# A change to a kernel

A Trainium2 kernel in raw Bass. Each change is traced through the code before it is run; then its result is given, and at the end why.

## The inputs

From the reference program:

~~~python
kernel_name = 'mk_seq_postln_d1_jaxref_r8_1b7d3c'
_drawn_inputs = setup_inputs
def setup_inputs(seed: int=0):
    np.random.seed(seed)
    _w = jnp.asarray
    def _L0_attn_setup():
        import jax, jax.numpy as jnp
        import numpy as np
        H, P, N, DM = (32, 64, 64, 128)
        DI = H * P
        TH = H * (N // 2)
        DPROJ = 2 * DI + 2 * N + H + TH + H
        def _rms(x, w, eps=1e-05):
            return x * jax.lax.rsqrt(jnp.mean(x * x, -1, keepdims=True) + eps) * w
        key = jax.random.key(seed)
        ks = jax.random.split(key, 5)
        return {'u': jax.random.normal(ks[0], (2, 256, DM), jnp.float32), 'in_proj_w': jax.random.normal(ks[1], (DPROJ, DM), jnp.float32) * (1.0 / np.sqrt(DM)), 'dt_bias': jax.random.normal(ks[2], (H,), jnp.float32), 'A_log': jnp.log(jax.random.uniform(ks[3], (H,), jnp.float32, 1.0, 16.0)), 'D': jnp.ones((H,), jnp.float32), 'B_norm_w': jnp.ones((N,), jnp.float32), 'C_norm_w': jnp.ones((N,), jnp.float32), 'B_bias': jnp.ones((H, N), jnp.float32), 'C_bias': jnp.ones((H, N), jnp.float32), 'norm_w': jnp.ones((DI,), jnp.float32), 'out_proj_w': jax.random.normal(ks[4], (DM, DI), jnp.float32) * (1.0 / np.sqrt(DI))}
    _L0_attn_in = _L0_attn_setup()
    def _L0_ffn_setup():
        import jax, jax.numpy as jnp
        import numpy as np
        TOP_K = 2
        CAP_FACTOR = 1.25
        MIN_CAPACITY = 4
        key = jax.random.key(seed)
        k1, k2, k3, k4 = jax.random.split(key, 4)
        B, T, C, E = (8, 256, 128, 8)
        x = jax.random.normal(k1, (B, T, C), dtype=jnp.float32)
        w_g = jax.random.normal(k2, (E, C), dtype=jnp.float32) * 0.02
        c_fc = jax.random.normal(k3, (E, C, 4 * C), dtype=jnp.float32) * 0.02
        c_proj = jax.random.normal(k4, (E, 4 * C, C), dtype=jnp.float32) * 0.02
        return {'x': x, 'w_g': w_g, 'c_fc': c_fc, 'c_proj': c_proj}
    _L0_ffn_in = _L0_ffn_setup()
    _d = {'L0_attn_u': _L0_attn_in['u'], 'L0_attn_in_proj_w': _L0_attn_in['in_proj_w'], 'L0_attn_dt_bias': _L0_attn_in['dt_bias'], 'L0_attn_A_log': _L0_attn_in['A_log'], 'L0_attn_D': _L0_attn_in['D'], 'L0_attn_B_norm_w': _L0_attn_in['B_norm_w'], 'L0_attn_C_norm_w': _L0_attn_in['C_norm_w'], 'L0_attn_B_bias': _L0_attn_in['B_bias'], 'L0_attn_C_bias': _L0_attn_in['C_bias'], 'L0_attn_norm_w': _L0_attn_in['norm_w'], 'L0_attn_out_proj_w': _L0_attn_in['out_proj_w'], 'L0_ffn_w_g': _L0_ffn_in['w_g'], 'L0_ffn_c_fc': _L0_ffn_in['c_fc'], 'L0_ffn_c_proj': _L0_ffn_in['c_proj']}
    _x0 = _d['L0_attn_u']
    _d['L0_attn_u'] = jax.random.normal(jax.random.fold_in(jax.random.key(seed), 1), (8, 256, 128), dtype=_x0.dtype)
    del _x0
    return _d
def setup_inputs(seed=0):
    import zlib
    import numpy as np
    out = dict(_drawn_inputs(seed))
    spreads = {'L0_attn_D': (1.0, 0.6),
     'L0_attn_B_norm_w': (1.0, 0.6),
     'L0_attn_C_norm_w': (1.0, 0.6),
     'L0_attn_B_bias': (1.0, 0.6),
     'L0_attn_C_bias': (1.0, 0.6),
     'L0_attn_norm_w': (1.0, 0.2)}
    factors = {'L0_ffn_w_g': 3.229, 'L0_ffn_c_fc': 3.105, 'L0_ffn_c_proj': 2.85}
    for name, (base, spread) in spreads.items():
        noise = np.random.default_rng([zlib.crc32(name.encode()), seed]).standard_normal(out[name].shape)
        drawn = base * np.exp(spread * noise) if base else spread * noise
        out[name] = jnp.asarray(drawn.astype(out[name].dtype))
    for name, factor in factors.items():
        out[name] = (out[name] * factor).astype(out[name].dtype)
    return out
~~~

## The kernel

This version passes the check below. Parts that the changes do not touch are left out, as marked.

~~~python
from contextlib import ExitStack
import concourse.bass as bass
import numpy as np
from concourse import mybir
F32 = mybir.dt.float32
BF16 = mybir.dt.bfloat16
U32 = mybir.dt.uint32
ALU = mybir.AluOpType
ACT = mybir.ActivationFunctionType
AX = mybir.AxisListType
BATCH, L, DM = 8, 256, 128
H, P, N = 32, 64, 64
DI = H * P
NH = N // 2
TOK = BATCH * L
TP = 128
NT = TOK // TP
TB = L // TP
EXP, TOPK, FF = 8, 2, 4 * DM
CAP = max(4, int(1.25 * TOK * TOPK / EXP))
EPS = 1e-5
HALVES = 2
HU = H // HALVES
PU = HU // 2
UNITS = BATCH * HALVES
DU = HU * P
W_S = L + TP
CR = 3 * HU
CN = 64
ROUND = float(1.5 * 2 ** 23)
TWO_PI = float(np.nextafter(np.float32(2 * np.pi), np.float32(0)))
HALF_PI = float(np.float32(np.pi / 2))
NEG = -1e30
def sbuf(nc, stack, name, shape, dt=F32):
    return stack.enter_context(nc.sbuf_tensor(name, shape, dt))
def semaphores(nc, stack, names):
    return {n: stack.enter_context(nc.semaphore(n)) for n in names.split()}
def setup_phase(nc, ins, keep, dram):
    CHUNKS = 4
    TC = TOK // CHUNKS
    st = ExitStack()
    with st:
        uT = sbuf(nc, st, "su_uT", [128, TOK + 1])
# ... lines 44 to 77 left out
        ps = [st.enter_context(nc.psum_tensor(f"su_ps{i}", [128, 512], F32)) for i in range(6)]
        pb = [st.enter_context(nc.psum_tensor(f"su_pb{i}", [128, 1024], BF16)) for i in range(2)]
# ... lines 80 to 85 left out
        RW = 2 * N + 4 * H
# ... lines 87 to 124 left out
        def _(pool):
            done = [0]
            def alone(ins_):
                done[0] += 1
                ins_.then_inc(s["su_set"], 1)
                pool.wait_ge(s["su_set"], done[0])
            P_ = nc.gpsimd
            alone(P_.memset(uT[:, TOK:TOK + 1], 0.0))
            alone(P_.memset(uni[:], 1.0))
            alone(P_.memset(ones[:], 1.0))
            alone(P_.memset(cs[:], 0.0))
            alone(P_.memset(bcp[N:128], 0.0))
            alone(P_.memset(keep["LS"][0:64], 1.0))
            alone(P_.memset(keep["half_pi"][:], HALF_PI))
            pool.wait_ge(s["su_small"], 16 * 8)
            P_.tensor_tensor(bcp[0:N], bbT[0:N], bcT[0:N], ALU.mult).then_inc(s["su_bcp"], 1)
            pool.wait_ge(s["su_bcp"], 1)
            for i in range(2):
                alone(P_.memset(keep["rh"][i][0:64], 0.0))
            pool.wait_ge(s["su_wbias"], 16)
            for k in (1, 3):
                for q in (0, 64):
                    alone(P_.tensor_scalar(keep["bias"][q:q + NH, k, :], keep["bias"][q:q + NH, k, :], -1.0, None, ALU.mult))
            pool.wait_ge(s["su_sg"], 2)
            pool.wait_ge(s["su_ln"], 2)
            P_.tensor_tensor(gam[:], sg[:, :, 0, :], dt2[:, :, 0, :], ALU.mult).then_inc(s["su_gam"], 1)
            P_.tensor_tensor(sg[:, :, 1, :], sg[:, :, 1, :], dt2[:, :, 1, :], ALU.mult).then_inc(s["su_gam"], 1)
            pool.wait_ge(s["su_gam"], 2)
            P_.tensor_tensor(keep["w"][:], gam[:], sg[:, :, 1, :], ALU.add).then_inc(s["su_gam"], 1)
            pool.wait_ge(s["su_nb"], 2 * NT)
            P_.tensor_tensor(cb[:], nb[:, :, 0, :], nb[:, :, 1, :], ALU.mult).then_inc(s["su_cb"], 1)
            alone(P_.memset(keep["Cr"][0:64, :, 1, :], 0.0))
            alone(P_.memset(keep["Cr"][64:128, :, 0, :], 0.0))
            pool.wait_ge(s["su_wout"], 32)
            alone(P_.tensor_tensor(keep["w_out"][:], keep["w_out"][:], keep["norm_w"][:].unsqueeze(2).to_broadcast([128, DI // 128, DM]), ALU.mult))
            pool.wait_ge(s["su_gam"], 3)
# ... lines 161 to 212 left out
        def _(act):
            A = nc.scalar
            def ones_of_heads(i):
                A.activation(keep["rh"][i][64:128], keep["hot"][64:128].unsqueeze(2).to_broadcast([64, HU, L]), ACT.Copy).then_inc(s["su_ones"], 1)
            act.wait_ge(s["su_hot"], 16)
            ones_of_heads(0)
            for p in range(0, NT // 2, 2):
                act.wait_ge(s["su_raw_ps"], p + 1)
                A.activation(raw[:, 2 * p:2 * p + 2, :].rearrange("p a c -> p (a c)"), ps[p % 4][:], ACT.Copy).then_inc(s["su_raw_act"], 1)
            act.wait_ge(s["su_raw_act"], 4)
            act.wait_ge(s["su_raw_dve"], 4)
            A.activation(sq[:].rearrange("p t k n -> p t (k n)"), raw[:, :, BC], ACT.Square).then_inc(s["su_sq"], 1)
            A.activation(sg[:, :, 0, :], raw[:, :, LAM], ACT.Sigmoid).then_inc(s["su_sg"], 1)
            A.activation(sg[:, :, 1, :], raw[:, :, LAM1], ACT.Sigmoid, scale=-1.0).then_inc(s["su_sg"], 1)
            act.wait_ge(s["su_x2"], 2)
            A.activation(ab2[:], x2[:], ACT.Abs).then_inc(s["su_abs"], 1)
            act.wait_ge(s["su_abs"], 1)
            act.wait_ge(s["su_small"], 16 * 8)
            A.activation(expa[:], alog[:], ACT.Exp).then_inc(s["su_expa"], 1)
            A.activation(ab2[:], ab2[:], ACT.Exp, scale=-1.0).then_inc(s["su_ex"], 1)
            act.wait_ge(s["su_ex"], 1)
            A.activation(ab2[:], ab2[:], ACT.Ln, bias=1.0).then_inc(s["su_ln"], 1)
            act.wait_ge(s["su_ms"], 1)
            A.activation(rs[:], nt[:], ACT.Sqrt).then_inc(s["su_rs"], 1)
            act.wait_ge(s["su_scan"], BATCH)
            A.activation(cum[:], cum[:], ACT.Copy, scale=float(1 / (2 * np.pi))).then_inc(s["su_cum"], 1)
            ones_of_heads(1)
            for q in range(4):
                t = slice(q * 512, (q + 1) * 512)
                act.wait_ge(s["su_v_ps"], q + 1)
                A.activation(vT[:, t], ps[q][:], ACT.Copy).then_inc(s["su_vT"], 1)
                A.activation(vN[:, t], ps[q][:], ACT.Copy, scale=-1.0).then_inc(s["su_vN"], 1)
            for i in range(0, 8, 2):
                decay_rows(act, lambda o, i_: A.activation(o, i_, ACT.Copy), i, s["su_ct_act"])
        @blk.vector
        def _(dve):
            chain = [0]
            def link(ins_):
                chain[0] += 1
                ins_.then_inc(s["su_dve"], 1)
                dve.wait_ge(s["su_dve"], chain[0])
            V = nc.vector
# ... lines 255 to 292 left out
            def part(k, a):
                return csv[:, a, :, :, k * HU:(k + 1) * HU]
            def heads(x, a):
                return x[:, a].rearrange("p b (f h) -> p b f h", f=HALVES)
# ... lines 297 to 326 left out
            link(V.tensor_tensor(own[:], own[:], gam[:], ALU.mult))
            link(V.tensor_tensor(own[:], own[:], dsk[:].unsqueeze(1).to_broadcast([128, NT, H]), ALU.add))
def attention_phase(nc, ins, keep, dram):
    AHEAD = 7
    RING = AHEAD + 1
    FIRST = 4
    EXPS = [[] for _ in range(HU)]
    for i in range(HU):
        EXPS[FIRST + i * (HU - FIRST) // HU].append(AHEAD + i)
    ROTATE = [[] for _ in range(HU)]
    for i in range(HU):
        ROTATE[FIRST - 1 + i * (HU - FIRST + 1) // HU].append(divmod(i, 2))
    TURN = {2 * j + 5: j for j in range(PU - 2)}
    st = ExitStack()
    with st:
        ub, cb_ = keep["u0"], keep["cum0"]
        v = sbuf(nc, st, "at_v", [128, 4, L])
        rh, Cr = keep["rh"], keep["Cr"]
        km = sbuf(nc, st, "at_km", [128, 512])
        sn = sbuf(nc, st, "at_sin", [128, 4, 512])
        co = sbuf(nc, st, "at_cos", [128, 4, 512])
        tmp = sbuf(nc, st, "at_tmp", [128, 2, 4, L])
        Br = sbuf(nc, st, "at_B", [128, PU, L])
        ex = sbuf(nc, st, "at_ex", [128, RING, W_S])
        G = sbuf(nc, st, "at_G", [128, 2, W_S])
        xw = sbuf(nc, st, "at_xw", [128, 2, TB, DU])
        xo = sbuf(nc, st, "at_xo", [128, 2, TB, DU])
        sz = sbuf(nc, st, "at_sz", [128, 2, TB, DU])
        yz = sbuf(nc, st, "at_yz", [128, TB, DU])
        yT = sbuf(nc, st, "at_yT", [128, PU, L])
        junk = sbuf(nc, st, "at_junk", [128, DU // 2], BF16)
        pp, pc, pe_ = ([st.enter_context(nc.psum_tensor(f"at_{n}{i}", [128, 512], F32)) for i in range(2)] for n in ("pp", "pc", "pe"))
        py = st.enter_context(nc.psum_tensor("at_py", [128, 512], F32))
        pt = st.enter_context(nc.psum_tensor("at_pt", [128, 512], F32))
        s = semaphores(nc, st, "c_low u_in cum_in v_in rh_in0 rh_in1 th_ps z_ps x_ps km_ok r_ok abs_ok sc_ok zc_ok silu_ok "
                               "xw_ok xs_ok xo_ok rope_ok b_ok c_ok e_ps e_ok c_ps g_ok y_ps y1_ok y2_ok t_ps t_ok sq_ok o_ps o_ok")
        blk = st.enter_context(nc.Block())
        w_theta, w_x, w_z, w_out = keep["w_theta"], keep["w_x"], keep["w_z"], keep["w_out"]
        bias, mask, identb, ident, LS = keep["bias"], keep["mask"], keep["ident_b"], keep["ident"], keep["LS"]
# ... lines 366 to 374 left out
        def _(sp):
            def load_sums(b):
                sp.dma_start(cb_[:], dram["cum"][:, bass.ds(b * L, L)]).then_inc(s["cum_in"], 16)
            def load_u(b):
                sp.dma_start(ub[:], ins["uT"][:, bass.ds(b * L, L)]).then_inc(s["u_in"], 16)
            def load_rows(b):
                for d in range(2):
                    sp.dma_start(v[d * N:(d + 1) * N], dram["v"][:, :, bass.ds(b * L, L)].rearrange("k r t -> r k t")).then_inc(s["v_in"], 16)
            def load_decays(par, b):
                for h in range(HU):
                    sp.dma_start(rh[par][h:CR:HU, h, :], dram["cT"][par, h:CR:HU, bass.ds(b * L, L)]).then_inc(s[f"rh_in{par}"], 16)
            def slot(n, par, bn, ba, bc):
                if ba is None:
                    return
                if not first(n):
                    sp.wait_ge(s["e_ps"], HU * n)
                load_decays(1 - par, ba)
                if par == 0 and bc is not None:
                    sp.wait_ge(s["th_ps"], 4 * (n + 2))
                    load_sums(bn + 1)
                    sp.wait_ge(s["z_ps"], 4 * (n + 2))
                    load_u(bn + 1)
                    sp.wait_ge(s["rope_ok"], PU * (n + 2))
                    load_rows(bn + 1)
            load_rows(0)
            load_decays(0, 0)
            slots(sp, slot)
        @blk.tensor
        def _(pe):
            def angles(a, par, b, q):
                if q == 0 and not first(b):
                    pe.wait_ge(s["cum_in"], 16 * b)
                if q >= 2:
                    pe.wait_ge(s["r_ok"], 4 * a + q - 1)
                elif not first(a):
                    pe.wait_ge(s["zc_ok"], 4 * a + q - 1)
                for k in range(2):
                    j = par * PU + 2 * q + k
                    last = nc.tensor.matmul(pp[q % 2][:, k * L:(k + 1) * L], w_theta[:, j * 128:(j + 1) * 128], cb_[:],
                                            start=True, stop=True)
                last.then_inc(s["th_ps"], 1)
            def project(a, par, b, q, w_, ready, done, before):
                tt, c = divmod(q, 2)
                if q < 2:
                    pe.wait_ge(s[before], 4 * a + q + 3)
                else:
                    pe.wait_ge(s[done], 4 * a + q - 1)
                if done == "xs_ok" and q == 0 and not first(b):
                    pe.wait_ge(s["u_in"], 16 * b)
                o = par * DU + c * 512
                nc.tensor.matmul(pp[q % 2][:], ub[:, tt * TP:(tt + 1) * TP], w_[:, o:o + 512], start=True, stop=True).then_inc(s[ready], 1)
            def decay(n, par, b, h):
                if h == 0:
# ... lines 428 to 444 left out
            def output(n, par, h):
                j, k = divmod(h, 2)
                if h == 0:
                    pe.wait_ge(s["xw_ok"], 4 * n + 4)
                pe.wait_ge(s["g_ok"], HU * n + h + 1)
                if k == 0 and not (first(n) and j == 0):
                    pe.wait_ge(s["y1_ok"], PU * n + j)
                y = py[:, 0:L].rearrange("p (a c) -> p a c", a=TB)[:, :, k * P:(k + 1) * P]
                g = G[:, h % 2]
                c = slice(h * P, (h + 1) * P)
                nc.tensor.matmul(y[:, 0], g[:, 0:TP], xw[:, par, 0, c], start=True, stop=True)
                nc.tensor.matmul(y[:, 1], g[:, TP:L], xw[:, par, 0, c], start=True, stop=False)
                nc.tensor.matmul(y[:, 1], g[:, L:W_S], xw[:, par, 1, c], start=False, stop=True).then_inc(s["y_ps"], 1)
            def turn(n, j):
                pe.wait_ge(s["y2_ok"], PU * n + j + 1)
                if j > 0:
                    pe.wait_ge(s["t_ok"], PU * n + j)
                elif not first(n):
                    pe.wait_ge(s["o_ok"], n)
                for tt in range(TB):
                    last = nc.tensor.transpose(pt[:, tt * TP:(tt + 1) * TP], yz[:, tt, j * 128:(j + 1) * 128], ident[:])
                last.then_inc(s["t_ps"], 1)
            def project_out(n, par):
                pe.wait_ge(s["t_ok"], PU * n + PU)
                for k in range(PU):
                    last = nc.tensor.matmul(pt[:, 0:L], w_out[:, par * PU + k, :], yT[:, k, :], start=(k == 0), stop=(k == PU - 1))
                last.then_inc(s["o_ps"], 1)
            def slot(n, par, bn, ba, bc):
                a, pa = n + 1, 1 - par
                for h in range(HU):
                    scores(n, h)
                    if h >= 1:
                        output(n, par, h - 1)
                    elif not first(n):
                        output(n - 1, pa, HU - 1)
                    if h < 2 and ba is not None:
                        angles(a, pa, ba, 2 + h)
                    if h >= HU - 2 and bc is not None:
                        angles(n + 2, par, bc, h - (HU - 2))
                    if not first(n):
                        if h in (1, 2):
                            turn(n - 1, PU - 3 + h)
                        if h == 4:
                            project_out(n - 1, pa)
                    if h in TURN:
                        turn(n, TURN[h])
                    for i in EXPS[h]:
                        if i < HU:
                            decay(n, par, bn, i)
                        elif ba is not None:
                            decay(a, pa, ba, i - HU)
                    if ba is not None:
                        if 5 <= h < 9:
                            project(a, pa, ba, h - 5, w_x, "x_ps", "xs_ok", "r_ok")
                        elif 9 <= h < 13:
                            project(a, pa, ba, h - 9, w_z, "z_ps", "zc_ok", "xs_ok")
            for q in range(4):
                angles(0, 0, 0, q)
            for q in range(4):
                project(0, 0, 0, q, w_x, "x_ps", "xs_ok", "r_ok")
            for q in range(4):
# ... lines 506 to 515 left out
            project_out(n, 1)
        @blk.scalar
        def _(act):
            def angles(a, q):
                act.wait_ge(s["r_ok"], 4 * a + q + 1)
                if not first(a):
                    act.wait_ge(s["rope_ok"], PU * (a - 1) + 2 * q + 2)
                nc.scalar.activation(co[:, q, :], sn[:, q, :], ACT.Abs).then_inc(s["abs_ok"], 1)
                act.wait_ge(s["abs_ok"], 4 * a + q + 1)
                nc.scalar.activation(sn[:, q, :], sn[:, q, :], ACT.Sin, scale=-TWO_PI).then_inc(s["sc_ok"], 1)
                nc.scalar.activation(co[:, q, :], co[:, q, :], ACT.Sin, scale=-TWO_PI, bias=keep["half_pi"][:, 0:1]).then_inc(s["sc_ok"], 1)
            def keep_x(a, pa, q):
                tt, c = divmod(q, 2)
                act.wait_ge(s["x_ps"], 4 * a + q + 1)
                if q == 0 and not first(a) and not (isinstance(a, int) and a == 1):
                    act.wait_ge(s["y1_ok"], PU * (a - 1))
                nc.scalar.activation(xo[:, pa, tt, c * 512:(c + 1) * 512], pp[q % 2][:], ACT.Copy).then_inc(s["xs_ok"], 1)
            def keep_z(a, pa, q):
                tt, c = divmod(q, 2)
                act.wait_ge(s["z_ps"], 4 * a + q + 1)
                if q == 0 and not first(a) and not (isinstance(a, int) and a == 1):
                    act.wait_ge(s["y2_ok"], PU * (a - 1))
                nc.scalar.activation(sz[:, pa, tt, c * 512:(c + 1) * 512], pp[q % 2][:], ACT.Copy).then_inc(s["zc_ok"], 1)
            def silu(n, par):
                act.wait_ge(s["zc_ok"], 4 * n + 4)
                for tt in range(TB):
                    nc.scalar.activation(sz[:, par, tt, :], sz[:, par, tt, :], ACT.Silu).then_inc(s["silu_ok"], 1)
            def decay(n, h):
                act.wait_ge(s["e_ps"], HU * n + h + 1)
                if not (first(n) and h < RING):
                    act.wait_ge(s["g_ok"], HU * n + h + 1 - RING)
                nc.scalar.activation(ex[:, h % RING], pe_[h % 2][:, 0:W_S], ACT.Exp).then_inc(s["e_ok"], 1)
            def turn(n, j):
                act.wait_ge(s["t_ps"], PU * n + j + 1)
                if j == 0 and not first(n):
                    act.wait_ge(s["o_ps"], n)
                nc.scalar.activation(yT[:, j, :], pt[:, 0:L], ACT.Copy).then_inc(s["t_ok"], 1)
            def squares(n, f):
                act.wait_ge(s["y2_ok"], PU * n + PU // 2 * (f + 1))
                for tt in range(TB):
                    if f or tt or not first(n):
                        act.wait_ge(s["sq_ok"], 2 * TB * n + TB * f + tt)
                    nc.scalar.activation(junk[:], yz[:, tt, f * 512:(f + 1) * 512], ACT.Square,
                                         accum_out=keep["ssq"][:, bass.ds(2 * TB * n + TB * f + tt, 1)]).then_inc(s["sq_ok"], 1)
            def slot(n, par, bn, ba, bc):
                a, pa = n + 1, 1 - par
                silu(n, par)
                for q in range(4):
                    if ba is not None:
                        angles(a, q)
                    if not first(n):
                        if q < 2:
                            turn(n - 1, PU - 2 + q)
                for h in range(FIRST, HU):
                    if h in TURN:
                        turn(n, TURN[h])
                    for i in EXPS[h]:
                        if i < HU:
                            decay(n, i)
                        elif ba is not None:
                            decay(a, i - HU)
                    if h == 6 and not first(n):
                        squares(n - 1, 1)
                    if h == 12:
                        squares(n, 0)
                    if ba is not None:
                        if 5 <= h < 9:
                            keep_x(a, pa, h - 5)
                        elif 9 <= h < 13:
                            keep_z(a, pa, h - 9)
            for q in range(4):
                angles(0, q)
            for q in range(4):
                keep_x(0, 0, q)
            for q in range(4):
# ... lines 591 to 599 left out
        def _(pool):
            def scale_x(a, pa, b, q):
                tt, c = divmod(q, 2)
                x3 = xo[:, pa, tt, c * 512:(c + 1) * 512].rearrange("p (h e) -> p h e", e=P)
                xw3 = xw[:, pa, tt, c * 512:(c + 1) * 512].rearrange("p (h e) -> p h e", e=P)
                w8, own8 = (keep[k][:, bass.ds(TB * b + tt, 1), pa * HU + c * 8:pa * HU + c * 8 + 8].rearrange("p o h -> p (o h)")
                            .unsqueeze(2).to_broadcast([128, 8, P]) for k in ("w", "own"))
                pool.wait_ge(s["xs_ok"], 4 * a + q + 1)
                if q == 0 and not first(a) and not (isinstance(a, int) and a == 1):
                    pool.wait_ge(s["y_ps"], HU * (a - 1))
                nc.gpsimd.tensor_tensor(xw3, x3, w8, ALU.mult).then_inc(s["xw_ok"], 1)
                nc.gpsimd.tensor_tensor(x3, x3, own8, ALU.mult).then_inc(s["xo_ok"], 1)
            def rotate(a, j):
                t = tmp[:, j % 2]
                pool.wait_ge(s["rope_ok"], PU * a + j + 1)
                if not first(a):
                    pool.wait_ge(s["c_ps"], HU * (a - 1) + 2 * j + 2)
                if not first(a):
                    nc.gpsimd.tensor_tensor(Br[:, j, :], t[:, 0], t[:, 1], ALU.add).then_inc(s["b_ok"], 1)
                pool.wait_ge(s["b_ok"], PU * a + j + 1)
                nc.gpsimd.tensor_tensor(Cr[0:64, j, 0, :], t[0:64, 2], t[0:64, 3], ALU.add).then_inc(s["c_low"], 1)
                pool.wait_ge(s["c_low"], PU * a + j + 1)
                nc.gpsimd.tensor_tensor(Cr[64:128, j, 1, :], t[64:128, 2], t[64:128, 3], ALU.add).then_inc(s["c_ok"], 1)
                pool.wait_ge(s["c_ok"], PU * a + j + 1)
            def unit(a, pa, b):
                for j in range(PU):
                    rotate(a, j)
                    if 1 <= j < 5:
                        scale_x(a, pa, b, j - 1)
            def slot(n, par, bn, ba, bc):
                if ba is not None:
                    unit(n + 1, 1 - par, ba)
            unit(0, 0, 0)
            slots(pool, slot)
        @blk.vector
        def _(dve):
            V = nc.vector
            def fold(a, q):
                dve.wait_ge(s["th_ps"], 4 * a + q + 1)
                if q > 0 or not first(a):
                    dve.wait_ge(s["r_ok"], 4 * a + q)
                V.tensor_scalar(km[:], pp[q % 2][:], ROUND, None, ALU.add).then_inc(s["km_ok"], 1)
                dve.wait_ge(s["km_ok"], 4 * a + q + 1)
                if not first(a):
                    dve.wait_ge(s["rope_ok"], PU * (a - 1) + 2 * q + 2)
                V.scalar_tensor_tensor(sn[:, q, :], km[:], ROUND, pp[q % 2][:], ALU.subtract, ALU.subtract).then_inc(s["r_ok"], 1)
            def rotate(a, pa, b, j, which):
                q, k = divmod(j, 2)
                J = pa * PU + j
                if which == 0:
                    dve.wait_ge(s["sc_ok"], 8 * a + 2 * q + 2)
                    if j == 0:
                        dve.wait_ge(s["v_in"], 32 * (b + 1))
                    if not (first(a) and j < 2):
                        dve.wait_ge(s["c_ok"], PU * a + j - 1)
                for kind in (2 * which, 2 * which + 1):
                    angle = (co, sn)[kind % 2][:, q, k * L:(k + 1) * L]
                    last = V.scalar_tensor_tensor(tmp[:, j % 2, kind], v[:, kind % 2 * 2 + kind // 2, :], bias[:, kind, J:J + 1], angle, ALU.add, ALU.mult)
                if which:
                    last.then_inc(s["rope_ok"], 1)
            def weigh(n, h):
                dve.wait_ge(s["e_ok"], HU * n + h + 1)
                dve.wait_ge(s["c_ps"], HU * n + h + 1)
                if not (first(n) and h < 2):
                    dve.wait_ge(s["y_ps"], HU * n + h - 1)
                V.tensor_tensor(G[:, h % 2], pc[h % 2][:, 0:W_S], ex[:, h % RING], ALU.mult).then_inc(s["g_ok"], 1)
            def gate(n, par, j):
                c = slice(j * 128, (j + 1) * 128)
                dve.wait_ge(s["y_ps"], HU * n + 2 * j + 2)
                if j == 0:
                    dve.wait_ge(s["xo_ok"], 4 * n + 4)
                    if not first(n):
                        dve.wait_ge(s["t_ps"], PU * n)
                        dve.wait_ge(s["sq_ok"], 2 * TB * n - TB)
                if j == PU // 2 and not first(n):
                    dve.wait_ge(s["sq_ok"], 2 * TB * n)
                V.tensor_tensor(yz[:, :, c], py[:, 0:L].rearrange("p (a c) -> p a c", a=TB), xo[:, par, :, c], ALU.add).then_inc(s["y1_ok"], 1)
                dve.wait_ge(s["y1_ok"], PU * n + j + 1)
                dve.wait_ge(s["silu_ok"], TB * n + TB)
                V.tensor_tensor(yz[:, :, c], yz[:, :, c], sz[:, par, :, c], ALU.mult).then_inc(s["y2_ok"], 1)
            def collect(n, par, b):
                dve.wait_ge(s["o_ps"], n + 1)
                att = keep["att"][:, bass.ds(b * L, L)]
                if par == 0:
                    V.tensor_copy(att, pt[:, 0:L]).then_inc(s["o_ok"], 1)
                else:
                    dve.wait_ge(s["o_ok"], n)
                    V.tensor_tensor(att, pt[:, 0:L], att, ALU.add).then_inc(s["o_ok"], 1)
            def slot(n, par, bn, ba, bc):
                a, pa = n + 1, 1 - par
                for h in range(HU):
                    weigh(n, h)
                    if h % 2 == 0:
                        if h >= 2:
                            gate(n, par, h // 2 - 1)
                        elif not first(n):
                            gate(n - 1, pa, PU - 1)
                    if h < 2 and ba is not None:
                        fold(a, 2 + h)
                    if h == 5 and not first(n):
                        collect(n - 1, pa, bn if par == 1 else bn - 1)
                    if ba is not None:
                        for j, which in ROTATE[h]:
                            rotate(a, pa, ba, j, which)
                    if h >= HU - 2 and bc is not None:
                        fold(n + 2, h - (HU - 2))
            for q in range(4):
                fold(0, q)
            for j in range(PU):
                rotate(0, 0, 0, j, 0)
                rotate(0, 0, 0, j, 1)
                dve.wait_ge(s["rope_ok"], j + 1)
                V.tensor_tensor(Br[:, j, :], tmp[:, j % 2, 0], tmp[:, j % 2, 1], ALU.add).then_inc(s["b_ok"], 1)
            fold(1, 0)
# ... lines 714 to 718 left out
def first(n):
    return isinstance(n, int) and n == 0
def moe_phase(nc, ins, keep, dram, out):
    KF = FF // 128
    CT = CAP // 128
    G = [(0, (CT + 1) // 2), ((CT + 1) // 2, CT)]
    WG = (G[0][1] - G[0][0]) * 128
    QT = 4
    NQ = EXP * CT
    NK = TOPK * NT
    assert CAP % 128 == 0 and WG <= 512 and TOPK * TOK == 4096
    st = ExitStack()
    with st:
# ... lines 732 to 763 left out
        km = sbuf(nc, st, "mo_km", [128, NT])
# ... lines 765 to 775 left out
        gate = sbuf(nc, st, "mo_gate", [128, 2, NT])
# ... lines 777 to 782 left out
        pu = [st.enter_context(nc.psum_tensor(f"mo_pu{i}", [128, 512], F32)) for i in range(4)]
        pd = [st.enter_context(nc.psum_tensor(f"mo_pd{i}", [128, 4, DM], F32)) for i in range(2)]
        px = [st.enter_context(nc.psum_tensor(f"mo_px{i}", [128, 512], F32)) for i in range(2)]
# ... lines 786 to 791 left out
        def _(sp):
            for q in range(NT // QT):
                sp.dma_start(u[:, QT * q:QT * (q + 1), :], ins["u"].rearrange("(t p) c -> p t c", p=128)[:, QT * q:QT * (q + 1), :]).then_inc(s[f"m_u{q}"], 16)
            for dst, src in ((wg[:], ins["w_g"][:, :]), (low[:], ins["low"][:, :]), (places[:], ins["places"]), (tiles[:], ins["tiles"]),
                             (ids[:], ins["ids"]), (pref[:], ins["pref"].partition_broadcast(128)), (base[:], ins["base"].partition_broadcast(128))):
                sp.dma_start(dst, src).then_inc(s["m_in"], 16)
            sp.wait_ge(s["m_zero"], 1)
            for i in range(NK // 4):
                sp.dma_start(back[i * 512:(i + 1) * 512, :].rearrange("(p r) c -> p (r c)", p=128), zero[:]).then_inc(s["m_zeroed"], 16)
            def load_weights(e, k):
                sp.dma_start(w1[:, k], ins["c_fc"][bass.ds(e, 1)].rearrange("o c f -> (o c) f")).then_inc(s[f"w_in{k}"], 16)
                sp.dma_start(w2[:, k], ins["c_proj"][bass.ds(e, 1)].rearrange("o (k p) c -> p (o k) c", p=128)).then_inc(s[f"w_in{k}"], 16)
            load_weights(0, 0)
            load_weights(1, 1)
            for q in range(NT // QT):
                sp.wait_ge(s["m_x1"], QT * (q + 1))
                sp.dma_start(x1d[q * QT * 128:(q + 1) * QT * 128, :].rearrange("(t p) c -> p t c", p=128), xr[:, QT * q:QT * (q + 1), :]).then_inc(s["m_x1_out"], 16)
            with sp.Fori(0, EXP // 2 - 1) as h:
                for k in range(2):
                    e = 2 * h + k
                    sp.wait_ge(s["dn_ps"], 2 * e + 2)
                    load_weights(e + 2, k)
            sp.wait_ge(s["m_x1_out"], 16 * (NT // QT))
            sp.wait_ge(s["y_out0"], 16 * CT * EXP // 2)
            sp.wait_ge(s["y_out1"], 16 * CT * EXP // 2)
            for q in range(NT // QT):
                for k in range(TOPK):
                    r = (k * NT + QT * q) * 128
                    sp.dma_start(gy[:, QT * q:QT * (q + 1), k, :], back[r:r + QT * 128, :].rearrange("(t p) c -> p t c", p=128)).then_inc(s[f"m_gy{q}"], 16)
            for q in range(NT // QT):
                sp.wait_ge(s["m_out"], QT * (q + 1))
                sp.dma_start(out.rearrange("(t p) c -> p t c", p=128)[:, QT * q:QT * (q + 1), :], xc[:, QT * q:QT * (q + 1), :]).then_inc(s["m_store"], 16)
            sp.wait_ge(s["m_store"], 16 * (NT // QT))
        @blk.gpsimd
        def _(pool):
            nc.gpsimd.memset(zero[:], 0.0).then_inc(s["m_zero"], 1)
            nc.gpsimd.memset(oneb[:], 1.0).then_inc(s["m_e"], 1)
            nc.gpsimd.memset(notf[:], 1.0).then_inc(s["m_e"], 1)
            pool.wait_ge(s["m_e"], 2)
            nc.gpsimd.memset(notf[:, :, 0:1], 0.0).then_inc(s["m_e"], 1)
            pool.wait_ge(s["m_ist"], 1)
            pool.wait_ge(s["m_in"], 16 * 7)
            nc.gpsimd.tensor_tensor(idt[:, :, 1, :], ist[:], ids[:, 1].unsqueeze(2).to_broadcast([128, NK, NQ]), ALU.mult).then_inc(s["m_idt"], 1)
            def gather(e):
                for t in range(CT):
                    i = e * CT + t
                    nc.gpsimd.indirect_dma_start(xs[:, e % 2, t, :], None, x1d[:, :], bass.IndirectOffsetOnAxis(ap=fetch[:, i:i + 1], axis=0),
                                                 bounds_check=TOK - 1, oob_is_err=False).then_inc(s[f"xs_in{e % 2}"], 16)
            def scatter(e):
                for g in range(2):
                    pool.wait_ge(s["ys_ok"], 2 * e + g + 1)
                    for t in range(*G[g]):
                        i = e * CT + t
                        nc.gpsimd.indirect_dma_start(back[:, :], bass.IndirectOffsetOnAxis(ap=send[:, i:i + 1], axis=0), ys[:, e % 2, t, :], None,
                                                     bounds_check=TOPK * TOK - 1, oob_is_err=False).then_inc(s[f"y_out{e % 2}"], 16)
            pool.wait_ge(s["m_fetch"], 1)
            pool.wait_ge(s["m_x1_out"], 16 * (NT // QT))
            gather(0)
            gather(1)
            pool.wait_ge(s["m_send"], 1)
            pool.wait_ge(s["m_zeroed"], 16 * (NK // 4))
            for e in range(EXP):
                if e + 2 < EXP:
                    pool.wait_ge(s["tr_ps"], 2 * e + 2)
                    gather(e + 2)
                scatter(e)
# ... lines 858 to 889 left out
            def turn(e, k, g, start):
                i = 2 * e + g
                if g == 0:
                    pe.wait_ge(s[f"xs_in{k}"], 16 * CT if start else 8 * CT * (e - k) + 16 * CT)
                if not start:
                    pe.wait_ge(s["xt_ok"], i - 1)
                for t in range(*G[g]):
                    c = (t - G[g][0]) * 128
                    last = nc.tensor.transpose(px[g][:, c:c + 128], xs[:, k, t, :], keep["ident"][:])
                last.then_inc(s["tr_ps"], 1)
# ... lines 900 to 988 left out
        def _(dve):
            V = nc.vector
            chain = [0]
            def link(ins_):
                chain[0] += 1
                ins_.then_inc(s["m_dve"], 1)
                dve.wait_ge(s["m_dve"], chain[0])
# ... lines 996 to 1145 left out
def build(nc, ins, out):
    st = ExitStack()
    with st:
        keep = {
            "w_theta": sbuf(nc, st, "w_theta", [128, H * 2 * NH]),
            "w_x": sbuf(nc, st, "w_x", [128, DI]),
            "w_z": sbuf(nc, st, "w_z", [128, DI]),
            "w_out": sbuf(nc, st, "w_out", [128, DI // 128, DM]),
# ... lines 1154 to 1164 left out
        dram = {
            "cum": nc.dram_tensor("scratch_cum", [128, TOK], F32, kind="Internal").ap(),
            "cT": nc.dram_tensor("scratch_cT", [HALVES, CR, TOK], BF16, kind="Internal").ap(),
            "x1": nc.dram_tensor("scratch_x1", [TOK, DM], F32, kind="Internal").ap(),
            "back": nc.dram_tensor("scratch_back", [TOPK * TOK, DM], F32, kind="Internal").ap(),
            "v": nc.dram_tensor("scratch_v", [4, N, TOK], F32, kind="Internal").ap(),
# ... lines 1171 to 1181 left out
def kernel(L0_attn_u, L0_attn_in_proj_w, L0_attn_dt_bias, L0_attn_A_log, L0_attn_D, L0_attn_B_norm_w, L0_attn_C_norm_w,
# ... lines 1183 to 1185 left out
    from concourse.bass_utils import run_bass_kernel_spmd
    def lay(a):
        return np.ascontiguousarray(a)
    u = np.asarray(L0_attn_u).reshape(TOK, DM)
    wT = np.asarray(L0_attn_in_proj_w).T
    off = 2 * DI + 2 * N
    th0 = off + H
    w_theta = wT[:, th0:th0 + H * NH].reshape(DM, H, 1, NH)
    w_theta = np.broadcast_to(w_theta, (DM, H, 2, NH)).reshape(DM, H * 2 * NH)
    w_small = np.concatenate([wT[:, 2 * DI:off + H], wT[:, th0 + H * NH:]], 1)
    nrm = np.asarray(L0_attn_norm_w)
    def bias_rows(a):
        a = np.asarray(a)
        straight = a.reshape(H // 2, 2 * N).T
        first, second = a[:, :NH], a[:, NH:]
        swapped = np.concatenate([second, first], 1).reshape(H // 2, 2 * N).T
        return straight, swapped
# ... lines 1203 to 1208 left out
        hot[CN + k * HU + np.arange(HU), np.arange(HU)] = 1
    entry = 1 + 128 * np.arange(TOPK * NT)[None, :] + i[:, None]
    arrays = {
        "uT": lay(u.T), "u": lay(u), "w_small": lay(w_small), "w_theta": lay(w_theta),
        "w_z": lay(wT[:, 0:DI]), "w_x": lay(wT[:, DI:2 * DI]),
        "w_out": lay(np.asarray(L0_attn_out_proj_w).T.reshape(DI // 128, 128, DM).transpose(1, 0, 2)),
        "norm_w": lay(nrm.reshape(DI // 128, 128).T),
# ... lines 1216 to 1232 left out
    ins = {k: nc.dram_tensor(f"in_{k}", a.shape, mybir.dt.from_np(a.dtype), kind="ExternalInput").ap() for k, a in arrays.items()}
    out = nc.dram_tensor("out", [TOK, DM], F32, kind="ExternalOutput").ap()
# ... lines 1235 to 1238 left out
~~~

## The check

Each version is built for the chip and then run in the instruction-level simulator with its race detector on. The run must end, and the outputs must be finite and agree with the reference within bounds. A version can fail by a data race, a semaphore race, a deadlock, NaN or inf, wrong values, a read of memory that it has not written, or a refusal by the build. The simulator fills memory that was never written with NaN and refuses most reads of bytes that still belong to an earlier tile.

## Change 1, to the kernel above

~~~diff
--- before.py
+++ after.py
@@ -21,6 +21,7 @@
 EPS = 1e-5
 HALVES = 2
 HU = H // HALVES
+HQ = 128 // NH
 PU = HU // 2
 UNITS = BATCH * HALVES
 DU = HU * P
@@ -327,15 +328,16 @@
             link(V.tensor_tensor(own[:], own[:], gam[:], ALU.mult))
             link(V.tensor_tensor(own[:], own[:], dsk[:].unsqueeze(1).to_broadcast([128, NT, H]), ALU.add))
 def attention_phase(nc, ins, keep, dram):
-    AHEAD = 7
+    AHEAD = 5
     RING = AHEAD + 1
-    FIRST = 4
+    FIRST = 3
+    TURNED = 3
     EXPS = [[] for _ in range(HU)]
     for i in range(HU):
         EXPS[FIRST + i * (HU - FIRST) // HU].append(AHEAD + i)
     ROTATE = [[] for _ in range(HU)]
     for i in range(HU):
-        ROTATE[FIRST - 1 + i * (HU - FIRST + 1) // HU].append(divmod(i, 2))
+        ROTATE[TURNED + i * (HU - TURNED) // HU].append(divmod(i, 2))
     TURN = {2 * j + 5: j for j in range(PU - 2)}
     st = ExitStack()
     with st:
@@ -343,8 +345,8 @@
         v = sbuf(nc, st, "at_v", [128, 4, L])
         rh, Cr = keep["rh"], keep["Cr"]
         km = sbuf(nc, st, "at_km", [128, 512])
-        sn = sbuf(nc, st, "at_sin", [128, 4, 512])
-        co = sbuf(nc, st, "at_cos", [128, 4, 512])
+        sc = sbuf(nc, st, "at_sc", [128, 2, 2, 2, L])
+        sc2 = sbuf(nc, st, "at_sc2", [128, 4, 2, 2, L])
         tmp = sbuf(nc, st, "at_tmp", [128, 2, 4, L])
         Br = sbuf(nc, st, "at_B", [128, PU, L])
         ex = sbuf(nc, st, "at_ex", [128, RING, W_S])
@@ -358,7 +360,7 @@
         pp, pc, pe_ = ([st.enter_context(nc.psum_tensor(f"at_{n}{i}", [128, 512], F32)) for i in range(2)] for n in ("pp", "pc", "pe"))
         py = st.enter_context(nc.psum_tensor("at_py", [128, 512], F32))
         pt = st.enter_context(nc.psum_tensor("at_pt", [128, 512], F32))
-        s = semaphores(nc, st, "c_low u_in cum_in v_in rh_in0 rh_in1 th_ps z_ps x_ps km_ok r_ok abs_ok sc_ok zc_ok silu_ok "
+        s = semaphores(nc, st, "c_low u_in cum_in v_in rh_in0 rh_in1 th_ps z_ps x_ps dup0 dup1 dup2 dup3 km_ok r_ok abs_ok sc_ok zc_ok silu_ok "
                                "xw_ok xs_ok xo_ok rope_ok b_ok c_ok e_ps e_ok c_ps g_ok y_ps y1_ok y2_ok t_ps t_ok sq_ok o_ps o_ok")
         blk = st.enter_context(nc.Block())
         w_theta, w_x, w_z, w_out = keep["w_theta"], keep["w_x"], keep["w_z"], keep["w_out"]
@@ -383,40 +385,48 @@
             def load_decays(par, b):
                 for h in range(HU):
                     sp.dma_start(rh[par][h:CR:HU, h, :], dram["cT"][par, h:CR:HU, bass.ds(b * L, L)]).then_inc(s[f"rh_in{par}"], 16)
+            def duplicate(a):
+                for g in range(2):
+                    sp.wait_ge(s["sc_ok"], 4 * a + 2 * g + 2)
+                    for c in range(2):
+                        for k in range(2):
+                            p = (2 * c + k) * NH
+                            for half in range(2):
+                                sp.dma_start(sc2[k * 2 * NH + half * NH:k * 2 * NH + (half + 1) * NH, 2 * g + c], sc[p:p + NH, g]).then_inc(s[f"dup{2 * g + c}"], 16)
             def slot(n, par, bn, ba, bc):
                 if ba is None:
                     return
+                duplicate(n + 1)
                 if not first(n):
                     sp.wait_ge(s["e_ps"], HU * n)
                 load_decays(1 - par, ba)
                 if par == 0 and bc is not None:
-                    sp.wait_ge(s["th_ps"], 4 * (n + 2))
+                    sp.wait_ge(s["th_ps"], 2 * (n + 2))
                     load_sums(bn + 1)
                     sp.wait_ge(s["z_ps"], 4 * (n + 2))
                     load_u(bn + 1)
                     sp.wait_ge(s["rope_ok"], PU * (n + 2))
                     load_rows(bn + 1)
             load_rows(0)
+            duplicate(0)
             load_decays(0, 0)
             slots(sp, slot)
         @blk.tensor
         def _(pe):
-            def angles(a, par, b, q):
-                if q == 0 and not first(b):
+            def angles(a, par, b, g):
+                if g == 0 and not first(b):
                     pe.wait_ge(s["cum_in"], 16 * b)
-                if q >= 2:
-                    pe.wait_ge(s["r_ok"], 4 * a + q - 1)
-                elif not first(a):
-                    pe.wait_ge(s["zc_ok"], 4 * a + q - 1)
+                if not first(a):
+                    pe.wait_ge(s["zc_ok"], 4 * a + g - 1)
                 for k in range(2):
-                    j = par * PU + 2 * q + k
-                    last = nc.tensor.matmul(pp[q % 2][:, k * L:(k + 1) * L], w_theta[:, j * 128:(j + 1) * 128], cb_[:],
+                    j = par * HU // HQ + 2 * g + k
+                    last = nc.tensor.matmul(pp[g][:, k * L:(k + 1) * L], w_theta[:, j * 128:(j + 1) * 128], cb_[:],
                                             start=True, stop=True)
                 last.then_inc(s["th_ps"], 1)
             def project(a, par, b, q, w_, ready, done, before):
                 tt, c = divmod(q, 2)
                 if q < 2:
-                    pe.wait_ge(s[before], 4 * a + q + 3)
+                    pe.wait_ge(s[before], 2 * a + q + 1 if before == "r_ok" else 4 * a + q + 3)
                 else:
                     pe.wait_ge(s[done], 4 * a + q - 1)
                 if done == "xs_ok" and q == 0 and not first(b):
@@ -477,8 +487,6 @@
                         output(n, par, h - 1)
                     elif not first(n):
                         output(n - 1, pa, HU - 1)
-                    if h < 2 and ba is not None:
-                        angles(a, pa, ba, 2 + h)
                     if h >= HU - 2 and bc is not None:
                         angles(n + 2, par, bc, h - (HU - 2))
                     if not first(n):
@@ -498,8 +506,8 @@
                             project(a, pa, ba, h - 5, w_x, "x_ps", "xs_ok", "r_ok")
                         elif 9 <= h < 13:
                             project(a, pa, ba, h - 9, w_z, "z_ps", "zc_ok", "xs_ok")
-            for q in range(4):
-                angles(0, 0, 0, q)
+            for g in range(2):
+                angles(0, 0, 0, g)
             for q in range(4):
                 project(0, 0, 0, q, w_x, "x_ps", "xs_ok", "r_ok")
             for q in range(4):
@@ -516,14 +524,15 @@
             project_out(n, 1)
         @blk.scalar
         def _(act):
-            def angles(a, q):
-                act.wait_ge(s["r_ok"], 4 * a + q + 1)
+            def angles(a, g):
+                act.wait_ge(s["r_ok"], 2 * a + g + 1)
                 if not first(a):
-                    act.wait_ge(s["rope_ok"], PU * (a - 1) + 2 * q + 2)
-                nc.scalar.activation(co[:, q, :], sn[:, q, :], ACT.Abs).then_inc(s["abs_ok"], 1)
-                act.wait_ge(s["abs_ok"], 4 * a + q + 1)
-                nc.scalar.activation(sn[:, q, :], sn[:, q, :], ACT.Sin, scale=-TWO_PI).then_inc(s["sc_ok"], 1)
-                nc.scalar.activation(co[:, q, :], co[:, q, :], ACT.Sin, scale=-TWO_PI, bias=keep["half_pi"][:, 0:1]).then_inc(s["sc_ok"], 1)
+                    act.wait_ge(s["rope_ok"], PU * (a - 1) + 4 * g + 4)
+                sine, cosine = sc[:, g, 0], sc[:, g, 1]
+                nc.scalar.activation(cosine, sine, ACT.Abs).then_inc(s["abs_ok"], 1)
+                act.wait_ge(s["abs_ok"], 2 * a + g + 1)
+                nc.scalar.activation(sine, sine, ACT.Sin, scale=-TWO_PI).then_inc(s["sc_ok"], 1)
+                nc.scalar.activation(cosine, cosine, ACT.Sin, scale=-TWO_PI, bias=keep["half_pi"][:, 0:1]).then_inc(s["sc_ok"], 1)
             def keep_x(a, pa, q):
                 tt, c = divmod(q, 2)
                 act.wait_ge(s["x_ps"], 4 * a + q + 1)
@@ -559,13 +568,15 @@
                                          accum_out=keep["ssq"][:, bass.ds(2 * TB * n + TB * f + tt, 1)]).then_inc(s["sq_ok"], 1)
             def slot(n, par, bn, ba, bc):
                 a, pa = n + 1, 1 - par
+                if ba is not None:
+                    angles(a, 0)
                 silu(n, par)
-                for q in range(4):
-                    if ba is not None:
-                        angles(a, q)
-                    if not first(n):
-                        if q < 2:
-                            turn(n - 1, PU - 2 + q)
+                if not first(n):
+                    turn(n - 1, PU - 2)
+                if ba is not None:
+                    angles(a, 1)
+                if not first(n):
+                    turn(n - 1, PU - 1)
                 for h in range(FIRST, HU):
                     if h in TURN:
                         turn(n, TURN[h])
@@ -583,8 +594,8 @@
                             keep_x(a, pa, h - 5)
                         elif 9 <= h < 13:
                             keep_z(a, pa, h - 9)
-            for q in range(4):
-                angles(0, q)
+            for g in range(2):
+                angles(0, g)
             for q in range(4):
                 keep_x(0, 0, q)
             for q in range(4):
@@ -634,26 +645,26 @@
         @blk.vector
         def _(dve):
             V = nc.vector
-            def fold(a, q):
-                dve.wait_ge(s["th_ps"], 4 * a + q + 1)
-                if q > 0 or not first(a):
-                    dve.wait_ge(s["r_ok"], 4 * a + q)
-                V.tensor_scalar(km[:], pp[q % 2][:], ROUND, None, ALU.add).then_inc(s["km_ok"], 1)
-                dve.wait_ge(s["km_ok"], 4 * a + q + 1)
+            def fold(a, g):
+                dve.wait_ge(s["th_ps"], 2 * a + g + 1)
+                if g > 0 or not first(a):
+                    dve.wait_ge(s["r_ok"], 2 * a + g)
+                V.tensor_scalar(km[:], pp[g][:], ROUND, None, ALU.add).then_inc(s["km_ok"], 1)
+                dve.wait_ge(s["km_ok"], 2 * a + g + 1)
                 if not first(a):
-                    dve.wait_ge(s["rope_ok"], PU * (a - 1) + 2 * q + 2)
-                V.scalar_tensor_tensor(sn[:, q, :], km[:], ROUND, pp[q % 2][:], ALU.subtract, ALU.subtract).then_inc(s["r_ok"], 1)
+                    for c in range(2):
+                        dve.wait_ge(s[f"dup{2 * g + c}"], 64 * a)
+                V.scalar_tensor_tensor(sc[:, g, 0].rearrange("p t l -> p (t l)"), km[:], ROUND, pp[g][:], ALU.subtract, ALU.subtract).then_inc(s["r_ok"], 1)
             def rotate(a, pa, b, j, which):
-                q, k = divmod(j, 2)
                 J = pa * PU + j
                 if which == 0:
-                    dve.wait_ge(s["sc_ok"], 8 * a + 2 * q + 2)
+                    dve.wait_ge(s[f"dup{2 * (j // 4) + j % 2}"], 64 * a + 64)
                     if j == 0:
                         dve.wait_ge(s["v_in"], 32 * (b + 1))
                     if not (first(a) and j < 2):
                         dve.wait_ge(s["c_ok"], PU * a + j - 1)
                 for kind in (2 * which, 2 * which + 1):
-                    angle = (co, sn)[kind % 2][:, q, k * L:(k + 1) * L]
+                    angle = sc2[:, 2 * (j // 4) + j % 2, 1 - kind % 2, j // 2 % 2, :]
                     last = V.scalar_tensor_tensor(tmp[:, j % 2, kind], v[:, kind % 2 * 2 + kind // 2, :], bias[:, kind, J:J + 1], angle, ALU.add, ALU.mult)
                 if which:
                     last.then_inc(s["rope_ok"], 1)
@@ -663,7 +674,15 @@
                 if not (first(n) and h < 2):
                     dve.wait_ge(s["y_ps"], HU * n + h - 1)
                 V.tensor_tensor(G[:, h % 2], pc[h % 2][:, 0:W_S], ex[:, h % RING], ALU.mult).then_inc(s["g_ok"], 1)
-            def gate(n, par, j):
+            def gate(n, par, j, parts=(0, 1)):
+                if 0 in parts:
+                    add_own(n, par, j)
+                if 1 in parts:
+                    c = slice(j * 128, (j + 1) * 128)
+                    dve.wait_ge(s["y1_ok"], PU * n + j + 1)
+                    dve.wait_ge(s["silu_ok"], TB * n + TB)
+                    V.tensor_tensor(yz[:, :, c], yz[:, :, c], sz[:, par, :, c], ALU.mult).then_inc(s["y2_ok"], 1)
+            def add_own(n, par, j):
                 c = slice(j * 128, (j + 1) * 128)
                 dve.wait_ge(s["y_ps"], HU * n + 2 * j + 2)
                 if j == 0:
@@ -674,9 +693,6 @@
                 if j == PU // 2 and not first(n):
                     dve.wait_ge(s["sq_ok"], 2 * TB * n)
                 V.tensor_tensor(yz[:, :, c], py[:, 0:L].rearrange("p (a c) -> p a c", a=TB), xo[:, par, :, c], ALU.add).then_inc(s["y1_ok"], 1)
-                dve.wait_ge(s["y1_ok"], PU * n + j + 1)
-                dve.wait_ge(s["silu_ok"], TB * n + TB)
-                V.tensor_tensor(yz[:, :, c], yz[:, :, c], sz[:, par, :, c], ALU.mult).then_inc(s["y2_ok"], 1)
             def collect(n, par, b):
                 dve.wait_ge(s["o_ps"], n + 1)
                 att = keep["att"][:, bass.ds(b * L, L)]
@@ -691,11 +707,11 @@
                     weigh(n, h)
                     if h % 2 == 0:
                         if h >= 2:
-                            gate(n, par, h // 2 - 1)
+                            gate(n, par, h // 2 - 1, (0,) if h == 2 else (0, 1))
                         elif not first(n):
                             gate(n - 1, pa, PU - 1)
-                    if h < 2 and ba is not None:
-                        fold(a, 2 + h)
+                    if h == 3:
+                        gate(n, par, 0, (1,))
                     if h == 5 and not first(n):
                         collect(n - 1, pa, bn if par == 1 else bn - 1)
                     if ba is not None:
@@ -703,8 +719,8 @@
                             rotate(a, pa, ba, j, which)
                     if h >= HU - 2 and bc is not None:
                         fold(n + 2, h - (HU - 2))
-            for q in range(4):
-                fold(0, q)
+            for g in range(2):
+                fold(0, g)
             for j in range(PU):
                 rotate(0, 0, 0, j, 0)
                 rotate(0, 0, 0, j, 1)
@@ -1147,7 +1163,7 @@
     st = ExitStack()
     with st:
         keep = {
-            "w_theta": sbuf(nc, st, "w_theta", [128, H * 2 * NH]),
+            "w_theta": sbuf(nc, st, "w_theta", [128, H * NH]),
             "w_x": sbuf(nc, st, "w_x", [128, DI]),
             "w_z": sbuf(nc, st, "w_z", [128, DI]),
             "w_out": sbuf(nc, st, "w_out", [128, DI // 128, DM]),
@@ -1190,8 +1206,6 @@
     wT = np.asarray(L0_attn_in_proj_w).T
     off = 2 * DI + 2 * N
     th0 = off + H
-    w_theta = wT[:, th0:th0 + H * NH].reshape(DM, H, 1, NH)
-    w_theta = np.broadcast_to(w_theta, (DM, H, 2, NH)).reshape(DM, H * 2 * NH)
     w_small = np.concatenate([wT[:, 2 * DI:off + H], wT[:, th0 + H * NH:]], 1)
     nrm = np.asarray(L0_attn_norm_w)
     def bias_rows(a):
@@ -1209,7 +1223,7 @@
         hot[CN + k * HU + np.arange(HU), np.arange(HU)] = 1
     entry = 1 + 128 * np.arange(TOPK * NT)[None, :] + i[:, None]
     arrays = {
-        "uT": lay(u.T), "u": lay(u), "w_small": lay(w_small), "w_theta": lay(w_theta),
+        "uT": lay(u.T), "u": lay(u), "w_small": lay(w_small), "w_theta": lay(wT[:, th0:th0 + H * NH]),
         "w_z": lay(wT[:, 0:DI]), "w_x": lay(wT[:, DI:2 * DI]),
         "w_out": lay(np.asarray(L0_attn_out_proj_w).T.reshape(DI // 128, 128, DM).transpose(1, 0, 2)),
         "norm_w": lay(nrm.reshape(DI // 128, 128).T),
~~~

### Trace

1. Hunks in order.
 - Constants: `HQ = 128 // NH` = 4. `AHEAD` 7→5, so `RING` 8→6; `FIRST` 4→3; new `TURNED = 3`.
 - Buffers: `at_sin`/`at_cos` go; `at_sc` [128,2,2,2,256] and `at_sc2` [128,4,2,2,256] come. Semaphores `dup0..dup3` come.
 - SP: new `duplicate`, called in the prologue and in each slot; the `th_ps` scale is 2 per unit.
 - PE: `angles` runs twice per unit into `pp[g]`; its `r_ok` wait goes; the `project` wait on `r_ok` is rescaled; the h<2 angles go.
 - ACT: `angles` works on `sc`; slot order changes.
 - DVE: `fold` writes `sc`; `rotate` reads `sc2`; `gate` is split, with part 1 of j=0 moved to h=3.
 - Host: `w_theta` loses its duplication, [128,2048]→[128,1024].

2. Does the index mapping give each head its own angle? The block is `par * HU // HQ + 2 * g + k`, that is 4·par+2g+k, at most 7; 8 blocks of 128 fill the 1024 columns. Row p of block t holds head 4(2g+t)+p//32 of its half. `duplicate` reads `p = (2 * c + k) * NH` and writes partitions k·64 and k·64+32 of slot 2g+c. So `sc2[k*64.., 2g+c, s, t]` holds head 8g+4t+2c+k, which is 2j+k with j=4g+2t+c. `rotate` uses slot `2 * (j // 4) + j % 2` and t=`j // 2 % 2`. For j=0: slot 0, t 0. For j=3: slot 1, t 1. For j=6: slot 2, t 1. For j=7: slot 3, t 1. All agree.

3. Sine or cosine? `sine, cosine = sc[:, g, 0], sc[:, g, 1]`. The old pick was `(co, sn)[kind % 2]`; the new index `1 - kind % 2` gives 1 (cosine) for even kinds and 0 for odd. Same choice. All 128 partitions of each of the four slots are written (k and half cover 0, 32, 64, 96) before any read of that slot.

4. DMA shapes: both sides are [32, 2, 2, 256] fp32, partitions from dim 0 only, 4 KiB contiguous per row. No repeated destination, and the descriptor count is tiny. Legal.

5. Counts of `dup`: per unit and slot, k×half = 4 DMAs, 64. `rotate` waits `64 * a + 64`, the full total of units 0..a. Could unit a+1's increments fill unit a's count? They are issued after `sc_ok` ≥ 4(a+1)+2g+2, which follows `fold(a+1, g)`, which waits `dup{2g+c}` ≥ 64(a+1) for both c. No mixing. The Trainium skill's DMA page warns that two transfers in flight on one semaphore make intermediate values meaningless; only full totals are used here.

6. WAR on `sc`. Its readers are ACT and the duplicate DMAs. `fold(a,g)` waits both dup slots at 64·a before writing `sc[:, g, 0]`. ACT writes `sc[:, g, 1]` only after `r_ok` ≥ 2a+g+1, behind that same fold. For a=1 the wait is 64, met by the prologue `duplicate(0)`. Inside `angles`, `abs_ok` ≥ 2a+g+1 orders the Abs before both in-place Sins, and SP waits for both increments: 4a+2g+2 is exactly the pair of g. Closed.

7. WAR on `sc2`: unit a's DMA overwrites what `rotate(a-1)` read. SP waits only on `sc_ok`; ACT's angles waited `rope_ok` ≥ PU·(a-1)+4g+4. Slots 2g and 2g+1 are read by j=4g..4g+3 exactly, and `rope_ok` is raised on the last of each j's four operations. For g=0, j=0..3; for g=1, j=4..7. The chain rope_ok → ACT → sc_ok → SP holds.

8. PSUM `pp`. Angles of unit a write `pp[g]` after z of unit a-1: q=2 used `pp[0]`, and its evacuation is `zc_ok` = 4a-1; q=3 gives 4a. The wait `4 * a + g - 1` is that. `project` x with q<2 waits `r_ok` 2a+q+1, the increment of the instruction that last reads `pp[q]`. The removed `r_ok` wait in angles served a second use of the bank within the unit, which no longer exists. `km` is guarded by `r_ok` ≥ 2a+g, the total just before.

9. `cum0` reload: `th_ps` ≥ 2(n+2) covers units 0..n+1, all angles of the old batch. Angles n+2 come at h=14,15 of slot n, after `cum_in` when g=0. SP reaches `load_sums` once `duplicate(n+1)` and the decay loads are issued, neither of which needs h=14. Closed.

10. Deadlock from SP waiting on `sc_ok` before `load_decays`? In slot n, ACT `angles(a,0)` needs `r_ok` 2n+3, from fold at h=14 of slot n-1 (or the prologue), and `rope_ok` 8n+4, finished in slot n-1. It therefore comes free. `turn(n-1, 6)` needs PE at h=1, with `y2_ok` from DVE h=14 of slot n-1. `angles(a,1)` follows. DVE's first rotate is at h=3 with g=0; g=1 starts at i=8, slot 3+104//16 = 9. Unit a's decays on PE start at i=11, slot 11, after `load_decays`. In the prologue, `duplicate(0)` needs only PE angles, folds and ACT angles, none needing `rh`. No cycle in printed lines.

11. Ring of 6 with `FIRST` 3. `EXPS[3]` holds items 5 and 6; ACT item 6 waits `g_ok` 16n+1 (weigh 0), available. Last i=15, slot 15, item 20 = unit a index 4, waits 16(n+1)-1, weigh 14. DVE weigh 14 needs item 14 (i=9, slot 10) and scores 14, already issued. Items 0..4 of a unit exist before its slot starts; weigh 5 uses the item made at h=3. `decay` on PE is partly left out. The prologue loops that consume `AHEAD` are unseen.

12. The split `gate`. At h=2 `add_own(n,0)` waits `t_ps` PU·n: PE issues turn 7 at h=2 after `output(n,1)`; that turn waits ACT turn 6, which waits PE turn 6 at h=1. Fine. Part 1 at h=3 waits `y1_ok` 8n+1 and `silu_ok`, raised by ACT after `angles(a,0)`, with no current-slot DVE dependence. Of the gate's two signals, PE `output(n,2)` needs only `y1_ok`, from h=2. `turn(n,0)` at h=5 needs `y2_ok` 8n+1, from h=3. `y2_ok` order stays j=0 at h=3, j=1 at h=4. The unit's last gate runs with both parts.

13. ACT reorder: silu after `angles(a,0)`, turns 6 and 7 still before h=3. `turn(n,0)` at h=5 waits `o_ps` n, from PE h=4, which waits `t_ok` 8n after turn 7. Consistent. ROTATE's values are unchanged: 3+13i//16 both before and after.

14. Space: attention changes by -16 KiB +8 +16 for angles, -3 KiB for `ex`, -4 KiB for `w_theta`: +1024 bytes. Other phases shrink by 4 KiB. The `keep` list is partly left out, so the total cannot be formed; growth is small. Four more semaphores are minor.

15. Operands: fold's last operation has one PSUM input; rotate's inputs all start at partition 0. The load of `w_theta` is in left-out lines; both its sides shrink to [128,1024].

16. Weighing: no fault follows from the printed lines. The riskiest new access is the DMA overwrite of `sc2` under DVE reads, closed by `act.wait_ge(s["rope_ok"], PU * (a - 1) + 4 * g + 4)`; the reuse of `sc` is closed by the dup waits in `fold`. Residual risk lies in the 1 KiB of growth and the unseen prologue and `slots`. The forecast is a pass.

Verdict before the run: it passes the check (chance of passing: 84 in 100).

### Result

The version failed with a data race.

~~~text
RaceCondition: Single-core race (core 0)
READ(at_ex) without proper synchronization with prior op WRITE(at_ex) which is Activation instruction #80, but this READ is only synchronized with Activation instructions through #76.
Prior Instruction I-2872 : ACT Activation wait:S[g_ok]>=11 out=[dt.float32@at_ex_set:[[2304, 128], [1, 384]]] in=[dt.float32@at_pe0_set:[[512, 128], [1, 384]], 0, 1, 0] func=ActivationFunctionType.Exp  update:S[e_ok]++1
Current Instruction I-4451 : DVE TensorTensor wait:S[y_ps]>=11 out=[dt.float32@at_G_set:[[768, 128], [1, 384]]] in=[dt.float32@at_pc0_set:[[512, 128], [1, 384]], dt.float32@at_ex_set:[[2304, 128], [1, 384]]] op=AluOpType.mult  update:S[g_ok]++1
~~~

## Trying a fix

The current instruction is `weigh(0, 12)`: its `y_ps` wait is 11 = h-1, and it reads ring slot 12 % 6 = 0. The prior one, ACT #80, waits `g_ok` >= 11 = 16+0+1-6, so it is `decay(1, 0)`, writing `ex[:, 0 % RING]`, also slot 0. Eleven weighs cover items 0 to 10, so item 12 can be overwritten unread. `AHEAD = 5` made `RING` 6, which does not divide `HU` = 16, while the slot index restarts in each unit. The wait must name the slot's previous item. For h below 6 that is 12, 13, 14, 15, 10, 11, at distance 4 (h < 4) or 10. Mending the wait keeps the smaller ring and adds no space. Every other printed rotation has length 2 and divides its unit.

~~~diff
--- before.py
+++ after.py
@@ -553,5 +553,6 @@
                 act.wait_ge(s["e_ps"], HU * n + h + 1)
                 if not (first(n) and h < RING):
-                    act.wait_ge(s["g_ok"], HU * n + h + 1 - RING)
+                    back = RING if h >= RING else HU - RING * ((HU - 1 - h) // RING)
+                    act.wait_ge(s["g_ok"], HU * n + h + 1 - back)
                 nc.scalar.activation(ex[:, h % RING], pe_[h % 2][:, 0:W_S], ACT.Exp).then_inc(s["e_ok"], 1)
             def turn(n, j):
~~~

Items 0 to 3 of unit n+1 now wait for weighs 12 to 15 of unit n, items 4 and 5 for 10 and 11. ACT reaches items 0 to 3 at h=11 to 14, so it waits for the DVE's next step. Those weighs need items 12 to 15, made by h=11 before item 0, and scores that PE issues before any decay needing the blocked item. No cycle appears and space is unchanged. A fault in left-out lines remains possible; a pass is likely. Chance of passing: 84 in 100.

The patched version passed the check.

The run confirms that the new wait closes the race and brings no deadlock in the simulator; the patched version was not run on a chip. It cures the fault and keeps the ring of 6. Items 0 to 3 of the next unit give up some run-ahead. "Every other printed rotation has length 2" is false: `sc2` has four slots, by `2 * (j // 4) + j % 2`. The order of the `scores` and `decay` calls in a slot is printed, but most of what they wait for on the PE is left out, so "No cycle appears" rests partly on left-out lines.

## Why change 1 failed

A slot index that restarts each unit and a release wait that always looks `RING` items back in a count that runs on across units agree only when the ring's depth divides the unit's length. The earlier depth of 8 divided `HU`, and that alone protected these lines.

A chip would be exposed too: independent engines order only through semaphores, as the Trainium skill's architecture page states, and the wrong decay would yield wrong finite values when the write wins (not run).

The trace in hindsight. Step 11 went wrong. It computed waits ("ACT item 6 waits `g_ok` 16n+1", "item 20 = unit a index 4, waits 16(n+1)-1") and asked only whether each could be reached, a deadlock question. It never asked whether the count covered the slot's last user. Its two samples happen to be safe: head 6 follows head 0, and next-unit head 4 follows head 10, which a count reaching weigh 14 covers. Next-unit head 0 was not sampled. The lines `RING = AHEAD + 1`, `ex[:, h % RING]` and `HU = H // HALVES` show the mismatch before any run.

Step 16 therefore ranked the wrong access as riskiest and forecast a pass. The head map of step 2, the `dup` totals of step 5, the ROTATE values of step 13 and the +1024 bytes of step 14 hold. The patched version passes with the ring still at 6, so the depth itself was not the fault, only the wait beside it.

To carry over. When a ring's depth changes and its slot index restarts each unit while its release count runs on, check that the depth divides the unit length; otherwise name, for the first heads of the next unit, the slot's last user and compare it with the head the wait releases.
